# Gated cross-attention weighting with a ternary-weight quantised SiLU feed-forward block

A Trainium2 kernel in raw Bass, and a series of changes to it. Each change is traced through the code, then its result is given.

The kernel runs four batches of four 128-row tiles, and each of the five engines executes its own instruction stream, with a prologue, a `Fori(0, B - 1)` loop and a peeled tail. Normalised `x` multiplies the query-key scores, a masked softmax with its maximum subtracted is gated and added into `xb`, and the result goes through a feed-forward layer with int8-range activations and ternary weights. The tensor engine writes gate, up, transposed and down results into the PSUM tensors `pG`, `pU`, `pT`, `pD` and `pA`, which the scalar and vector engines evacuate. Buffers such as `hid`, `xm`, `xqT` and `silu_o` have two slots chosen by tile parity or chunk parity, while `hidT` and `pD` have one. Ordering between engines comes from semaphores with rising thresholds, and five of them start from `CREDIT`, which their waits include.

## The inputs

The reference program's inputs, by name, type and shape:

~~~text
x: float32 [4, 512, 512]
ctx_512: float32 [4, 512, 128]
mask_SxS2_bk1: bool [512, 512]
mask_BxS2_bf0: bool [4, 512]
g_xattn: float32 [1]
g_ffn: float32 [1]
L0_xattn_Wq: float32 [128, 128]
L0_xattn_bq: float32 [128]
L0_xattn_Wk: float32 [128, 128]
L0_xattn_bk: float32 [128]
L0_ffn_w_gate: float32 [2048, 512]
L0_ffn_w_up: float32 [2048, 512]
L0_ffn_w_down: float32 [512, 2048]
~~~

## The kernel

This version passes the check below.

~~~python
from contextlib import ExitStack
import numpy as np
import concourse.bass as bass
from concourse import mybir
F32 = mybir.dt.float32
F16 = mybir.dt.float16
BF16 = mybir.dt.bfloat16
U8 = mybir.dt.uint8
ALU = mybir.AluOpType
ACT = mybir.ActivationFunctionType
AX = mybir.AxisListType
P = 128
B, S, D = 4, 512, 512
H = 128
I = 2048
TILES = S // P
KD = D // P
KI = I // P
NC = I // 512
EPS_LN = 1e-5
EPS_Q = 1e-5
QMAX = 127.0
LOW = 1536.0
ROUND = 1.5 * 2.0 ** 23
MAGIC = ROUND + float(0x6600)
MASKED = -1.5e38
NEG = -3.4028234663852886e38
SCALING = float(H) ** -0.5
def flamingo_block(nc, x, ctxT, attn_mask, pad_mask, g_xattn, g_ffn, wqT, bq, wkT, bk,
                   w_gateT, w_upT, w_downT, out):
    stack = ExitStack()
    with stack:
        def sb(name, shape, dt=F32):
            return stack.enter_context(nc.sbuf_tensor(name, shape, dt))
        def pb(name, shape, dt=F32):
            return stack.enter_context(nc.psum_tensor(name, shape, dt))
        def sem(name):
            return stack.enter_context(nc.semaphore(name))
        stage_a = sb("stage_a", [P, NC, KD * 512])
        stage_b = sb("stage_b", [P, NC, KD * 512])
        gate_w = sb("gate_w", [P, NC, KD, 512], BF16)
        up_w = sb("up_w", [P, NC, KD, 512], BF16)
        down_w = sb("down_w", [P, NC, KD, 512], BF16)
        abs_part = sb("abs_part", [P, 3, NC])
        wscale = sb("wscale", [P, 3])
        wneg = sb("wneg", [P, 3])
        winv = sb("winv", [P, 3])
        wsum = sb("wsum", [P, 3])
        ws127 = sb("ws127", [P, 2])
        tanh_raw = sb("tanh_raw", [P, 2])
        tanh_g = sb("tanh_g", [P, 2])
        down_k = sb("down_k", [P, 1])
        down_t = sb("down_t", [P, 1])
        ones = sb("ones", [P, P])
        ident32 = sb("ident32", [P, P])
        ident = sb("ident", [P, P], F16)
        round_c = sb("round_c", [P, 1])
        magic_c = sb("magic_c", [P, 1])
        halves = sb("halves", [P, 2])
        wq_s = sb("wq_s", [P, H])
        wk_s = sb("wk_s", [P, H])
        bias_s = sb("bias_s", [P, 2])
        bqs = sb("bqs", [P, 1])
        ctx_s = sb("ctx_s", [P, S])
        qT = sb("qT", [P, S])
        kT = sb("kT", [P, S])
        attn_u8 = sb("attn_u8", [P, TILES, S], U8)
        pad_u8 = sb("pad_u8", [P, B, S], U8)
        attn_bias = sb("attn_bias", [P, TILES, S])
        pad_bias = sb("pad_bias", [P, B, S])
        mask_bias = sb("mask_bias", [P, 2, S])
        xa = sb("xa", [P, TILES, D])
        xb = sb("xb", [P, TILES, D])
        xn = sb("xn", [P, 2, D])
        probs = sb("probs", [P, TILES, S])
        st1 = sb("st1", [P, TILES, 6])
        mv1 = sb("mv1", [P, TILES, 2])
        negm1 = sb("negm1", [P, TILES])
        ve1 = sb("ve1", [P, TILES])
        rstd1 = sb("rstd1", [P, TILES])
        mx = sb("mx", [P, TILES])
        negmx = sb("negmx", [P, TILES])
        sums = sb("sums", [P, TILES])
        ssum = sb("ssum", [P, TILES])
        rsum = sb("rsum", [P, TILES])
        rgate = sb("rgate", [P, TILES])
        st2 = sb("st2", [P, TILES, 6])
        mv2 = sb("mv2", [P, 2, 2])
        ve2 = sb("ve2", [P, 2])
        sd2 = sb("sd2", [P, 2, 2])
        xm = sb("xm", [P, 2, D])
        am1 = sb("am1", [P, TILES])
        den1 = sb("den1", [P, TILES])
        rec1 = sb("rec1", [P, TILES])
        ninv1 = sb("ninv1", [P, 2])
        act_scale = sb("act_scale", [P, TILES, 2])
        rec_up = sb("rec_up", [P, TILES])
        xqT = sb("xqT", [P, 2, KD, P], BF16)
        silu_o = sb("silu_o", [P, 2, 512])
        hid = sb("hid", [P, 2, I])
        am2 = sb("am2", [P, TILES])
        den2 = sb("den2", [P, TILES])
        rec2 = sb("rec2", [P, TILES])
        inv2 = sb("inv2", [P, TILES])
        out_scale = sb("out_scale", [P, 2])
        hidT = sb("hidT", [P, KI, P], BF16)
        pG = [pb(f"pG{i}", [P, 512]) for i in range(2)]
        pU = [pb(f"pU{i}", [P, 512]) for i in range(2)]
        pT = [pb(f"pT{i}", [P, 8, P], F16) for i in range(2)]
        pD = pb("pD", [P, 512])
        pA = pb("pA", [P, 512])
        pA16 = pA[:, 0:256].bitcast(F16).rearrange("p (k t) -> p k t", k=KD)
        small_loaded = sem("small_loaded")
        wqk_loaded = sem("wqk_loaded")
        mask_loaded = sem("mask_loaded")
        ctx_loaded = sem("ctx_loaded")
        xa_loaded = [sem(f"xa_loaded{j}") for j in range(TILES)]
        xb_loaded = [sem(f"xb_loaded{j}") for j in range(TILES)]
        w_loaded = [sem(f"w_loaded{n}") for n in range(3 * NC)]
        stored = [sem(f"stored{j}") for j in range(TILES)]
        consts = sem("consts")
        ident_made = sem("ident_made")
        bias_made = sem("bias_made")
        tanh_done = sem("tanh_done")
        bqs_done = sem("bqs_done")
        abs_done = sem("abs_done")
        wsum_done = sem("wsum_done")
        wsum_read = sem("wsum_read")
        wscale_done = sem("wscale_done")
        wrecip_done = sem("wrecip_done")
        w_clipped = sem("w_clipped")
        w_rounded = sem("w_rounded")
        w_ready = sem("w_ready")
        down_k_step = sem("down_k_step")
        q_done = sem("q_done")
        k_done = sem("k_done")
        q_ready = sem("q_ready")
        k_ready = sem("k_ready")
        stats1_part = sem("stats1_part")
        stats1_done = sem("stats1_done")
        pool1_step = sem("pool1_step")
        xn_ready = sem("xn_ready")
        mask_ready = sem("mask_ready")
        score_done = sem("score_done")
        scored = sem("scored")
        masked = sem("masked")
        negmx_ready = sem("negmx_ready")
        exp_done = sem("exp_done")
        rsum_done = sem("rsum_done")
        rgate_ready = sem("rgate_ready")
        x2_ready = sem("x2_ready")
        stats2_part = sem("stats2_part")
        stats2_done = sem("stats2_done")
        pool2_step = sem("pool2_step")
        std_ready = sem("std_ready")
        xm_ready = sem("xm_ready")
        am1_done = sem("am1_done")
        den1_done = sem("den1_done")
        rec1_done = sem("rec1_done")
        ninv1_ready = sem("ninv1_ready")
        scale_ready = sem("scale_ready")
        rec_up_done = sem("rec_up_done")
        xq_ready = sem("xq_ready")
        xT_done = sem("xT_done")
        xqT_ready = sem("xqT_ready")
        gate_done = sem("gate_done")
        up_done = sem("up_done")
        silu_done = sem("silu_done")
        prod_done = sem("prod_done")
        am2_done = sem("am2_done")
        den2_done = sem("den2_done")
        rec2_done = sem("rec2_done")
        inv2_done = sem("inv2_done")
        oscale_done = sem("oscale_done")
        hid_ready = sem("hid_ready")
        hidT_done = sem("hidT_done")
        hidT_ready = sem("hidT_ready")
        down_done = sem("down_done")
        final_ready = sem("final_ready")
        CREDIT = 1
        def held(engine, value):
            return value if isinstance(value, int) else engine.snap(engine.to_reg(value))
        stages = [stage_a, stage_b, stage_a]
        ternary = [gate_w, up_w, down_w]
        w_dram = [w_gateT, w_upT, w_downT]
        block = stack.enter_context(nc.Block())
        @block.sync
        def _(sp):
            def load_xa(b, j):
                if not isinstance(b, int) or b > 0:
                    sp.wait_ge(xn_ready, TILES * b - TILES + j + 1)
                sp.dma_start(xa[:, j, :], x[b, j * P:(j + 1) * P, :]).then_inc(xa_loaded[j], 16)
            def load_xb(b, j):
                if not isinstance(b, int) or b > 0:
                    at = held(sp, 16 * b + (CREDIT if j == 3 else 0))
                    sp.wait_ge(consts, 5)
                    sp.wait_ge(stored[j], at)
                sp.dma_start(xb[:, j, :], x[b, j * P:(j + 1) * P, :]).then_inc(xb_loaded[j], 16)
            def load_ctx(b):
                if not isinstance(b, int) or b > 0:
                    sp.wait_ge(k_done, b)
                sp.dma_start(ctx_s[:, :], ctxT[b]).then_inc(ctx_loaded, 16)
            def store(b, j):
                at = held(sp, TILES * b + j + 1 + CREDIT)
                sp.wait_ge(consts, 5)
                sp.wait_ge(final_ready, at)
                sp.dma_start(out[b, j * P:(j + 1) * P, :], xb[:, j, :]).then_inc(stored[j], 16)
            def load_w(m, n):
                if m == 2:
                    sp.wait_ge(w_ready, n + 1)
                if m < 2:
                    src = w_dram[m].rearrange("(k p) n -> p k n", p=P)[:, :, n * 512:(n + 1) * 512]
                else:
                    src = w_dram[m].rearrange("(n k p) o -> n p k o", p=P, k=KD)[n]
                sp.dma_start(stages[m][:, n, :].rearrange("p (k n) -> p k n", k=KD), src)\
                  .then_inc(w_loaded[NC * m + n], 16)
            sp.sem_inc(stored[3], CREDIT)
            sp.dma_start(wq_s[:, :], wqT).then_inc(wqk_loaded, 16)
            sp.dma_start(wk_s[:, :], wkT).then_inc(wqk_loaded, 16)
            load_ctx(0)
            sp.dma_start(bias_s[:, 0:1], bq.rearrange("(p a) -> p a", a=1)).then_inc(small_loaded, 16)
            sp.dma_start(bias_s[:, 1:2], bk.rearrange("(p a) -> p a", a=1)).then_inc(small_loaded, 16)
            sp.dma_start(tanh_raw[:, 0:1], g_xattn.rearrange("(p a) -> p a", a=1).broadcast_to([P, 1]))\
              .then_inc(small_loaded, 16)
            sp.dma_start(tanh_raw[:, 1:2], g_ffn.rearrange("(p a) -> p a", a=1).broadcast_to([P, 1]))\
              .then_inc(small_loaded, 16)
            sp.dma_start(attn_u8[:, :, :], attn_mask.rearrange("(j p) t -> p j t", p=P))\
              .then_inc(mask_loaded, 16)
            sp.dma_start(pad_u8[:, :, :], pad_mask.rearrange("(a b) t -> a b t", a=1).broadcast_to([P, B, S]))\
              .then_inc(mask_loaded, 16)
            for j in range(TILES):
                load_xa(0, j)
            for n in range(NC):
                load_w(0, n)
            for j in range(3):
                load_xb(0, j)
            for n in range(NC):
                load_w(1, n)
            for n in range(NC):
                load_w(2, n)
            with sp.Fori(0, B - 1) as b:
                for j in range(TILES):
                    load_xa(b + 1, j)
                load_ctx(b + 1)
                at = held(sp, 16 * b + CREDIT)
                sp.wait_ge(consts, 5)
                sp.wait_ge(stored[3], at)
                sp.dma_start(xb[:, 3, :], x[b, 3 * P:4 * P, :]).then_inc(xb_loaded[3], 16)
                for j in range(TILES):
                    store(b, j)
                    if j < 3:
                        load_xb(b + 1, j)
            load_xb(B - 1, 3)
            for j in range(TILES):
                store(B - 1, j)
            for j in range(TILES):
                sp.wait_ge(stored[j], 16 * B + (CREDIT if j == 3 else 0))
        @block.gpsimd
        def _(pool):
            pool.memset(round_c[:, :], ROUND).then_inc(consts, 1)
            pool.memset(magic_c[:, :], MAGIC).then_inc(consts, 1)
            pool.memset(ones[:, :], 1.0).then_inc(consts, 1)
            pool.memset(halves[:, 0:1], 0.5).then_inc(consts, 1)
            pool.memset(halves[:, 1:2], -0.5).then_inc(consts, 1)
            pool.memset(ident32[:, :], 0.0).then_inc(ident_made, 1)
            pool.wait_ge(ident_made, 1)
            pool.affine_select(out=ident32[:, :], in_=ident32[:, :], compare_op=ALU.not_equal, fill=1.0,
                               base=0, pattern=[[-1, P]], channel_multiplier=1).then_inc(ident_made, 1)
            pool.wait_ge(ident_made, 2)
            pool.tensor_copy(ident[:, :], ident32[:, :]).then_inc(ident_made, 1)
            pool.wait_ge(mask_loaded, 32)
            pool.tensor_scalar(attn_bias[:, :, :], attn_u8[:, :, :], MASKED, 1.0, ALU.mult, ALU.mult)\
                .then_inc(bias_made, 1)
            pool.tensor_scalar(pad_bias[:, :, :], pad_u8[:, :, :], MASKED, 1.0, ALU.mult, ALU.mult)\
                .then_inc(bias_made, 1)
            pool.wait_ge(consts, 5)
            pool.wait_ge(bias_made, 2)
            def norm_x(b, j):
                t = TILES * b + j
                at = held(pool, t + 1)
                pool.wait_ge(consts, 5)
                pool.wait_ge(stats1_done, at)
                pool.tensor_scalar(ve1[:, j:j + 1], mv1[:, j, 1:2], EPS_LN, 1.0, ALU.add, ALU.mult)\
                    .then_inc(pool1_step, 1)
                pool.tensor_scalar(negm1[:, j:j + 1], mv1[:, j, 0:1], -1.0, 0.0, ALU.mult, ALU.add)\
                    .then_inc(pool1_step, 1)
                pool.wait_ge(pool1_step, 3 * t + 2)
                pool.tensor_tensor(rstd1[:, j:j + 1], ve1[:, j:j + 1], halves[:, 1:2], ALU.pow)\
                    .then_inc(pool1_step, 1)
                at = held(pool, 3 * t + 3)
                read = held(pool, t - 1)
                pool.wait_ge(consts, 5)
                pool.wait_ge(pool1_step, at)
                if not isinstance(b, int) or t >= 2:
                    pool.wait_ge(masked, read)
                pool.tensor_scalar(xn[:, j % 2, :], xa[:, j, :], negm1[:, j:j + 1], rstd1[:, j:j + 1],
                                   ALU.add, ALU.mult).then_inc(xn_ready, 1)
                pool.tensor_tensor(mask_bias[:, j % 2, :], attn_bias[:, j, :], pad_bias[:, b, :], ALU.add)\
                    .then_inc(mask_ready, 1)
            def std_x2(b, j):
                t = TILES * b + j
                at = held(pool, t + 1)
                pool.wait_ge(consts, 5)
                pool.wait_ge(stats2_done, at)
                pool.tensor_scalar(ve2[:, j % 2:j % 2 + 1], mv2[:, j % 2, 1:2], EPS_LN, 1.0, ALU.add, ALU.mult)\
                    .then_inc(pool2_step, 1)
                pool.wait_ge(pool2_step, t + 1)
                pool.tensor_tensor(sd2[:, j % 2, :], ve2[:, j % 2:j % 2 + 1].broadcast_to([P, 2]), halves[:, :], ALU.pow)\
                    .then_inc(std_ready, 1)
            for j in range(TILES):
                norm_x(0, j)
            std_x2(0, 0)
            std_x2(0, 1)
            with pool.Fori(0, B - 1) as b:
                std_x2(b, 2)
                norm_x(b + 1, 0)
                norm_x(b + 1, 1)
                std_x2(b, 3)
                norm_x(b + 1, 2)
                norm_x(b + 1, 3)
                std_x2(b + 1, 0)
                std_x2(b + 1, 1)
            std_x2(B - 1, 2)
            std_x2(B - 1, 3)
        @block.scalar
        def _(act):
            def weight_abs(m, n):
                act.wait_ge(w_loaded[NC * m + n], 16)
                act.activation(ternary[m][:, n, :, :].rearrange("p k n -> p (k n)"), stages[m][:, n, :], ACT.Abs,
                               accum_out=abs_part[:, m, n:n + 1]).then_inc(abs_done, 1)
            def weight_round(m, n):
                act.wait_ge(w_clipped, NC * m + n + 1)
                act.activation(stages[m][:, n, :], stages[m][:, n, :], ACT.Identity,
                               scale=winv[:, m:m + 1], bias=round_c[:, :]).then_inc(w_rounded, 1)
            def q_copy(b):
                act.wait_ge(q_done, b + 1)
                act.activation(qT[:, :], pA[:, :], ACT.Identity, scale=SCALING, bias=bqs[:, :]).then_inc(q_ready, 1)
            def k_copy(b):
                act.wait_ge(k_done, b + 1)
                act.activation(kT[:, :], pA[:, :], ACT.Identity, bias=bias_s[:, 1:2]).then_inc(k_ready, 1)
            def exps(b):
                act.wait_ge(negmx_ready, b + 1)
                for j in range(TILES):
                    act.activation(probs[:, j, :], probs[:, j, :], ACT.Exp, bias=negmx[:, j:j + 1],
                                   accum_out=sums[:, j:j + 1]).then_inc(exp_done, 1)
            def centre(b, j):
                t = TILES * b + j
                act.wait_ge(stats2_done, t + 1)
                if not isinstance(b, int) or t >= 2:
                    act.wait_ge(xT_done, t - 1)
                act.activation(xm[:, j % 2, :], xb[:, j, :], ACT.Identity, scale=-1.0,
                               bias=mv2[:, j % 2, 0:1]).then_inc(xm_ready, 1)
            def quantise_x(b, j):
                t = TILES * b + j
                act.wait_ge(ninv1_ready, t + 1)
                act.activation(xm[:, j % 2, :], xm[:, j % 2, :], ACT.Identity,
                               scale=ninv1[:, j % 2:j % 2 + 1], bias=magic_c[:, :]).then_inc(xq_ready, 1)
            def silu(b, j, n):
                t = TILES * b + j
                c = NC * t + n
                act.wait_ge(gate_done, c + 1)
                if n == 0:
                    act.wait_ge(scale_ready, t + 1)
                if not isinstance(b, int) or c >= 2:
                    act.wait_ge(prod_done, c - 1)
                act.activation(silu_o[:, n % 2, :], pG[n % 2][:, :], ACT.Silu,
                               scale=act_scale[:, j, 0:1]).then_inc(silu_done, 1)
            act.wait_ge(small_loaded, 64)
            act.activation(tanh_g[:, :], tanh_raw[:, :], ACT.Tanh).then_inc(tanh_done, 1)
            act.wait_ge(bqs_done, 1)
            q_copy(0)
            k_copy(0)
            for n in range(NC):
                weight_abs(0, n)
            exps(0)
            act.wait_ge(consts, 5)
            act.wait_ge(wrecip_done, 1)
            for n in range(NC):
                weight_round(0, n)
            centre(0, 0)
            quantise_x(0, 0)
            centre(0, 1)
            quantise_x(0, 1)
            for n in range(NC):
                weight_abs(1, n)
            act.wait_ge(wrecip_done, 2)
            weight_round(1, 0)
            for n in range(NC):
                if n < NC - 1:
                    weight_round(1, n + 1)
                silu(0, 0, n)
            for n in range(NC):
                weight_abs(2, n)
            act.wait_ge(wrecip_done, 3)
            for n in range(NC):
                weight_round(2, n)
            def turn(b, last):
                for j in range(TILES):
                    nxt = (b, j + 1) if j < TILES - 1 else (b + 1, 0)
                    quant = (b, j + 2) if j < 2 else (b + 1, j - 2)
                    more = not (last and j == TILES - 1)
                    if more:
                        silu(*nxt, 0)
                    if j == 0 and not last:
                        q_copy(b + 1)
                    if more:
                        silu(*nxt, 1)
                    if j == 0 and not last:
                        k_copy(b + 1)
                    if not last or j < 2:
                        centre(*quant)
                    if more:
                        silu(*nxt, 2)
                    if not last or j < 2:
                        quantise_x(*quant)
                    if more:
                        silu(*nxt, 3)
                    if j == 1 and not last:
                        exps(b + 1)
            with act.Fori(0, B - 1) as b:
                turn(b, False)
            turn(B - 1, True)
        @block.tensor
        def _(pe):
            def weight_sum(m):
                pe.wait_ge(abs_done, NC * (m + 1))
                pe.matmul(pD[:, 0:NC], ones[:, :], abs_part[:, m, :], start=True, stop=True)\
                  .then_inc(wsum_done, 1)
            def project(b, w, ready, done):
                pe.wait_ge(ctx_loaded, 16 * b + 16)
                pe.matmul(pA[:, :], w[:, :], ctx_s[:, :], start=True, stop=True).then_inc(done, 1)
            def scores(b, j):
                pe.matmul(pA[:, :], qT[:, j * P:(j + 1) * P], kT[:, :], start=True, stop=True)\
                  .then_inc(score_done, 1)
            def transpose_x(b, j):
                t = TILES * b + j
                pe.wait_ge(xq_ready, t + 1)
                halves16 = xm[:, j % 2, :].bitcast(F16).rearrange("p (c two) -> p c two", two=2)
                for k in range(KD):
                    ins = pe.transpose(pA16[:, k, :], halves16[:, k * P:(k + 1) * P, 0], ident[:, :])
                ins.then_inc(xT_done, 1)
            def gate_up(b, j, n):
                t = TILES * b + j
                c = NC * t + n
                if n == 0:
                    pe.wait_ge(xqT_ready, t + 1)
                first = isinstance(b, int) and c < 2
                if not first:
                    pe.wait_ge(silu_done, c - 1)
                for k in range(KD):
                    ins = pe.matmul(pG[n % 2][:, :], xqT[:, j % 2, k, :], gate_w[:, n, k, :],
                                    start=k == 0, stop=k == KD - 1)
                ins.then_inc(gate_done, 1)
                if isinstance(b, int) and b == 0 and j == 0:
                    pe.wait_ge(w_ready, NC + n + 1)
                if not first:
                    pe.wait_ge(prod_done, c - 1)
                for k in range(KD):
                    ins = pe.matmul(pU[n % 2][:, :], xqT[:, j % 2, k, :], up_w[:, n, k, :],
                                    start=k == 0, stop=k == KD - 1)
                ins.then_inc(up_done, 1)
            def transpose_hidden(b, j):
                t = TILES * b + j
                pe.wait_ge(hid_ready, t + 1)
                pe.wait_ge(hidT_ready, 2 * t + CREDIT)
                halves16 = hid[:, j % 2, :].bitcast(F16).rearrange("p (c two) -> p c two", two=2)
                for h in range(2):
                    for k in range(8):
                        c0 = (8 * h + k) * P
                        ins = pe.transpose(pT[h][:, k, :], halves16[:, c0:c0 + P, 0], ident[:, :])
                    ins.then_inc(hidT_done, 1)
            def down(b, j):
                t = TILES * b + j
                pe.wait_ge(final_ready, t + CREDIT)
                for h in range(2):
                    pe.wait_ge(hidT_ready, 2 * t + h + 1 + CREDIT)
                    for k in range(8 * h, 8 * h + 8):
                        ins = pe.matmul(pD[:, :], hidT[:, k, :], down_w[:, k // KD, k % KD, :],
                                        start=k == 0, stop=k == KI - 1)
                ins.then_inc(down_done, 1)
            pe.sem_inc(hidT_done, CREDIT)
            pe.sem_inc(down_done, CREDIT)
            pe.wait_ge(consts, 5)
            pe.wait_ge(ident_made, 3)
            pe.wait_ge(wqk_loaded, 32)
            project(0, wq_s, None, q_done)
            pe.wait_ge(q_ready, 1)
            project(0, wk_s, None, k_done)
            pe.wait_ge(k_ready, 1)
            for j in range(TILES):
                if j:
                    pe.wait_ge(scored, j)
                scores(0, j)
            weight_sum(0)
            pe.wait_ge(scored, TILES)
            transpose_x(0, 0)
            pe.wait_ge(xqT_ready, 1)
            transpose_x(0, 1)
            pe.wait_ge(wsum_read, 1)
            weight_sum(1)
            pe.wait_ge(w_ready, NC)
            for n in range(NC):
                gate_up(0, 0, n)
            pe.wait_ge(wsum_read, 2)
            weight_sum(2)
            pe.wait_ge(wsum_read, 3)
            def turn(b, last):
                for j in range(TILES):
                    nxt = (b, j + 1) if j < TILES - 1 else (b + 1, 0)
                    quant = (b, j + 2) if j < 2 else (b + 1, j - 2)
                    more = not (last and j == TILES - 1)
                    a = TILES * (b + 1)
                    if more:
                        gate_up(*nxt, 0)
                    if j == 0 and not last:
                        pe.wait_ge(xqT_ready, TILES * b + 2)
                        project(b + 1, wq_s, None, q_done)
                    if j == 1 and not last:
                        pe.wait_ge(xqT_ready, TILES * b + 3)
                        scores(b + 1, 2)
                    if more:
                        gate_up(*nxt, 1)
                    if j == 0 and not last:
                        pe.wait_ge(q_ready, b + 2)
                        project(b + 1, wk_s, None, k_done)
                    if j == 1 and not last:
                        pe.wait_ge(scored, a + 3)
                        scores(b + 1, 3)
                    transpose_hidden(b, j)
                    if more:
                        gate_up(*nxt, 2)
                    if j == 0 and not last:
                        pe.wait_ge(k_ready, b + 2)
                        scores(b + 1, 0)
                    if more:
                        gate_up(*nxt, 3)
                    if j == 0 and not last:
                        pe.wait_ge(scored, a + 1)
                        scores(b + 1, 1)
                    if not last or j < 2:
                        if j < 2 and not last:
                            pe.wait_ge(scored, a + 2 * j + 2)
                        else:
                            pe.wait_ge(xqT_ready, TILES * b + 2 + j)
                        transpose_x(*quant)
                    if j == 0:
                        pe.wait_ge(w_ready, 3 * NC)
                    down(b, j)
            with pe.Fori(0, B - 1) as b:
                turn(b, False)
            turn(B - 1, True)
        @block.vector
        def _(dve):
            def stats_x(b, j):
                t = TILES * b + j
                dve.wait_ge(xa_loaded[j], 16 * b + 16)
                dve.bn_stats(st1[:, j, :], xa[:, j, :]).then_inc(stats1_part, 1)
                at = held(dve, t + 1)
                dve.wait_ge(consts, 5)
                dve.wait_ge(stats1_part, at)
                dve.bn_aggr(mv1[:, j, :], st1[:, j, :]).then_inc(stats1_done, 1)
            def score(b, j):
                t = TILES * b + j
                dve.wait_ge(score_done, t + 1)
                dve.wait_ge(xn_ready, t + 1)
                dve.tensor_tensor(probs[:, j, :], pA[:, :], xn[:, j % 2, :], ALU.mult).then_inc(scored, 1)
                at = held(dve, t + 1)
                dve.wait_ge(consts, 5)
                dve.wait_ge(scored, at)
                dve.wait_ge(mask_ready, t + 1)
                dve.tensor_tensor_reduce(probs[:, j, :], probs[:, j, :], mask_bias[:, j % 2, :], 1.0, NEG,
                                         ALU.add, ALU.max, mx[:, j:j + 1]).then_inc(masked, 1)
            def negate_max(b):
                dve.wait_ge(masked, TILES * b + TILES)
                dve.wait_ge(exp_done, TILES * b)
                dve.tensor_scalar(negmx[:, :], mx[:, :], -1.0, None, ALU.mult).then_inc(negmx_ready, 1)
            def gate_sums(b):
                dve.wait_ge(exp_done, TILES * b + TILES)
                dve.scalar_tensor_tensor(ssum[:, :], mx[:, :], MASKED / 2, sums[:, :], ALU.is_gt, ALU.mult)\
                   .then_inc(rsum_done, 1)
                dve.wait_ge(rsum_done, 2 * b + 1)
                dve.reciprocal(rsum[:, :], ssum[:, :]).then_inc(rsum_done, 1)
                dve.wait_ge(rsum_done, 2 * b + 2)
                dve.tensor_scalar(rgate[:, :], rsum[:, :], tanh_g[:, 0:1], None, ALU.mult)\
                   .then_inc(rgate_ready, 1)
            def residual1(b, j):
                t = TILES * b + j
                dve.wait_ge(rgate_ready, b + 1)
                dve.wait_ge(xb_loaded[j], 16 * b + 16)
                dve.scalar_tensor_tensor(xb[:, j, :], probs[:, j, :], rgate[:, j:j + 1], xb[:, j, :],
                                         ALU.mult, ALU.add).then_inc(x2_ready, 1)
                dve.wait_ge(x2_ready, t + 1)
                dve.bn_stats(st2[:, j, :], xb[:, j, :]).then_inc(stats2_part, 1)
                at = held(dve, t + 1)
                dve.wait_ge(consts, 5)
                dve.wait_ge(stats2_part, at)
                dve.bn_aggr(mv2[:, j % 2, :], st2[:, j, :]).then_inc(stats2_done, 1)
            def inverse_x(b, j):
                t = TILES * b + j
                dve.wait_ge(xm_ready, t + 1)
                dve.tensor_reduce(am1[:, j:j + 1], xm[:, j % 2, :], AX.X, ALU.max, apply_absolute_value=True)\
                   .then_inc(am1_done, 1)
                dve.wait_ge(am1_done, t + 1)
                dve.wait_ge(std_ready, t + 1)
                dve.scalar_tensor_tensor(den1[:, j:j + 1], sd2[:, j % 2, 0:1], QMAX * EPS_Q, am1[:, j:j + 1],
                                         ALU.mult, ALU.add).then_inc(den1_done, 1)
                dve.wait_ge(den1_done, t + 1)
                dve.reciprocal(rec1[:, j:j + 1], den1[:, j:j + 1]).then_inc(rec1_done, 1)
                dve.wait_ge(rec1_done, t + 1)
                dve.tensor_scalar(ninv1[:, j % 2:j % 2 + 1], rec1[:, j:j + 1], -QMAX, None, ALU.mult)\
                   .then_inc(ninv1_ready, 1)
            def sum_scales(b, j):
                t = TILES * b + j
                dve.tensor_scalar(act_scale[:, j, :], ws127[:, :], den1[:, j:j + 1], sd2[:, j % 2, 1:2],
                                  ALU.mult, ALU.mult).then_inc(scale_ready, 1)
                dve.wait_ge(scale_ready, t + 1)
                dve.reciprocal(rec_up[:, j:j + 1], act_scale[:, j, 1:2]).then_inc(rec_up_done, 1)
            def copy_xT(b, j):
                t = TILES * b + j
                dve.wait_ge(xT_done, t + 1)
                if not isinstance(b, int) or t >= 2:
                    dve.wait_ge(up_done, NC * (t - 1))
                dve.tensor_scalar(xqT[:, j % 2, :, :], pA16, -LOW, None, ALU.add).then_inc(xqT_ready, 1)
            def product(b, j, n):
                t = TILES * b + j
                c = NC * t + n
                dve.wait_ge(up_done, c + 1)
                dve.wait_ge(silu_done, c + 1)
                if n == 0 and (not isinstance(b, int) or t >= 2):
                    dve.wait_ge(hidT_done, 2 * t - 2 + CREDIT)
                dve.tensor_tensor(hid[:, j % 2, n * 512:(n + 1) * 512], pU[n % 2][:, :], silu_o[:, n % 2, :],
                                  ALU.mult).then_inc(prod_done, 1)
            def quantise_hidden(b, j):
                t = TILES * b + j
                dve.wait_ge(prod_done, NC * (t + 1))
                dve.tensor_reduce(am2[:, j:j + 1], hid[:, j % 2, :], AX.X, ALU.max, apply_absolute_value=True)\
                   .then_inc(am2_done, 1)
                dve.wait_ge(am2_done, t + 1)
                dve.wait_ge(rec_up_done, t + 1)
                dve.scalar_tensor_tensor(den2[:, j:j + 1], rec_up[:, j:j + 1], QMAX * EPS_Q, am2[:, j:j + 1],
                                         ALU.mult, ALU.add).then_inc(den2_done, 1)
                dve.wait_ge(den2_done, t + 1)
                dve.reciprocal(rec2[:, j:j + 1], den2[:, j:j + 1]).then_inc(rec2_done, 1)
                dve.wait_ge(rec2_done, t + 1)
                dve.tensor_scalar(inv2[:, j:j + 1], rec2[:, j:j + 1], QMAX, None, ALU.mult).then_inc(inv2_done, 1)
                dve.wait_ge(inv2_done, t + 1)
                dve.tensor_scalar(hid[:, j % 2, :], hid[:, j % 2, :], inv2[:, j:j + 1], MAGIC, ALU.mult, ALU.add)\
                   .then_inc(hid_ready, 1)
            def scale_out(b, j):
                dve.tensor_scalar(out_scale[:, j % 2:j % 2 + 1], den2[:, j:j + 1], act_scale[:, j, 1:2],
                                  down_k[:, :], ALU.mult, ALU.mult).then_inc(oscale_done, 1)
            def copy_hiddenT(b, j, h):
                t = TILES * b + j
                dve.wait_ge(hidT_done, 2 * t + h + 1 + CREDIT)
                if h == 0:
                    dve.wait_ge(down_done, t + CREDIT)
                dve.tensor_scalar(hidT[:, 8 * h:8 * h + 8, :], pT[h][:, :, :], -LOW, None, ALU.add)\
                   .then_inc(hidT_ready, 1)
            def residual2(b, j):
                t = TILES * b + j
                dve.wait_ge(down_done, t + 1 + CREDIT)
                dve.wait_ge(oscale_done, t + 1)
                dve.scalar_tensor_tensor(xb[:, j, :], pD[:, :], out_scale[:, j % 2:j % 2 + 1], xb[:, j, :],
                                         ALU.mult, ALU.add).then_inc(final_ready, 1)
            def weight_scale(m):
                dve.wait_ge(wsum_done, m + 1)
                dve.tensor_reduce(wsum[:, m:m + 1], pD[:, 0:NC], AX.X, ALU.add).then_inc(wsum_read, 1)
                dve.wait_ge(wsum_read, m + 1)
                dve.tensor_scalar(wscale[:, m:m + 1], wsum[:, m:m + 1], 1.0 / (D * I), EPS_Q, ALU.mult, ALU.add)\
                   .then_inc(wscale_done, 1)
                dve.wait_ge(wscale_done, m + 1)
                dve.reciprocal(winv[:, m:m + 1], wscale[:, m:m + 1]).then_inc(wrecip_done, 1)
                dve.tensor_scalar(wneg[:, m:m + 1], wscale[:, m:m + 1], -1.0, None, ALU.mult)\
                   .then_inc(down_k_step, 1)
                dve.wait_ge(down_k_step, m + 1)
            def weight_clip(m, n):
                dve.tensor_scalar(stages[m][:, n, :], stages[m][:, n, :], wscale[:, m:m + 1], wneg[:, m:m + 1],
                                  ALU.min, ALU.max).then_inc(w_clipped, 1)
            def weight_ternary(m, n):
                dve.wait_ge(w_rounded, NC * m + n + 1)
                dve.tensor_scalar(ternary[m][:, n, :, :], stages[m][:, n, :].rearrange("p (k n) -> p k n", k=KD),
                                  -ROUND, None, ALU.add).then_inc(w_ready, 1)
            dve.sem_inc(hidT_ready, CREDIT)
            dve.sem_inc(final_ready, CREDIT)
            dve.wait_ge(small_loaded, 64)
            dve.tensor_scalar(bqs[:, :], bias_s[:, 0:1], SCALING, None, ALU.mult).then_inc(bqs_done, 1)
            for j in range(TILES):
                stats_x(0, j)
            for j in range(TILES):
                score(0, j)
            negate_max(0)
            weight_scale(0)
            for n in range(NC):
                weight_clip(0, n)
            dve.wait_ge(tanh_done, 1)
            gate_sums(0)
            residual1(0, 0)
            for n in range(NC):
                weight_ternary(0, n)
            residual1(0, 1)
            inverse_x(0, 0)
            inverse_x(0, 1)
            copy_xT(0, 0)
            copy_xT(0, 1)
            weight_scale(1)
            dve.tensor_scalar(ws127[:, :], wscale[:, 0:2], 1.0 / QMAX, None, ALU.mult).then_inc(down_k_step, 1)
            dve.wait_ge(down_k_step, 3)
            for n in range(NC):
                weight_clip(1, n)
            sum_scales(0, 0)
            sum_scales(0, 1)
            for n in range(NC):
                weight_ternary(1, n)
                if n:
                    product(0, 0, n - 1)
            product(0, 0, NC - 1)
            quantise_hidden(0, 0)
            dve.wait_ge(wsum_done, 3)
            dve.tensor_reduce(wsum[:, 2:3], pD[:, 0:NC], AX.X, ALU.add).then_inc(wsum_read, 1)
            dve.wait_ge(wsum_read, 3)
            dve.tensor_scalar(wscale[:, 2:3], wsum[:, 2:3], 1.0 / (D * I), EPS_Q, ALU.mult, ALU.add)\
               .then_inc(wscale_done, 1)
            dve.wait_ge(wscale_done, 3)
            dve.reciprocal(winv[:, 2:3], wscale[:, 2:3]).then_inc(wrecip_done, 1)
            dve.tensor_scalar(wneg[:, 2:3], wscale[:, 2:3], -1.0, None, ALU.mult).then_inc(down_k_step, 1)
            dve.tensor_scalar(down_t[:, :], wscale[:, 2:3], tanh_g[:, 1:2], None, ALU.mult).then_inc(down_k_step, 1)
            dve.wait_ge(down_k_step, 5)
            dve.tensor_scalar(down_k[:, :], down_t[:, :], 1.0 / QMAX, None, ALU.mult).then_inc(down_k_step, 1)
            dve.wait_ge(down_k_step, 6)
            for n in range(NC):
                weight_clip(2, n)
            for n in range(NC):
                weight_ternary(2, n)
            scale_out(0, 0)
            def turn(b, last):
                for j in range(TILES):
                    nxt = (b, j + 1) if j < TILES - 1 else (b + 1, 0)
                    quant = (b, j + 2) if j < 2 else (b + 1, j - 2)
                    more = not (last and j == TILES - 1)
                    q = not last or j < 2
                    if q:
                        residual1(*quant)
                    if more:
                        product(*nxt, 0)
                    if j == 1 and not last:
                        score(b + 1, 2)
                    if more:
                        product(*nxt, 1)
                    if j == 1 and not last:
                        score(b + 1, 3)
                        negate_max(b + 1)
                    if j == 0 and not last:
                        stats_x(b + 1, 0)
                        stats_x(b + 1, 1)
                    copy_hiddenT(b, j, 0)
                    copy_hiddenT(b, j, 1)
                    if q:
                        inverse_x(*quant)
                        sum_scales(*quant)
                    if more:
                        product(*nxt, 2)
                    if j == 0 and not last:
                        score(b + 1, 0)
                    if more:
                        product(*nxt, 3)
                    if j == 0 and not last:
                        score(b + 1, 1)
                    if q:
                        copy_xT(*quant)
                    if more:
                        quantise_hidden(*nxt)
                        scale_out(*nxt)
                    if j == 0 and not last:
                        stats_x(b + 1, 2)
                        stats_x(b + 1, 3)
                    residual2(b, j)
                    if j == 1 and not last:
                        gate_sums(b + 1)
            with dve.Fori(0, B - 1) as b:
                turn(b, False)
            turn(B - 1, True)
_INS = ["x", "ctx_512", "mask_SxS2_bk1", "mask_BxS2_bf0", "g_xattn", "g_ffn", "L0_xattn_Wq", "L0_xattn_bq",
        "L0_xattn_Wk", "L0_xattn_bk", "L0_ffn_w_gate", "L0_ffn_w_up", "L0_ffn_w_down"]
_TRANSPOSED = ("ctx_512", "L0_xattn_Wq", "L0_xattn_Wk", "L0_ffn_w_gate", "L0_ffn_w_up", "L0_ffn_w_down")
def kernel(**inputs):
    import concourse.bacc as bacc
    from concourse.bass_utils import run_bass_kernel_spmd
    nc = bacc.Bacc("TRN2", target_bir_lowering=False, num_devices=1)
    arrays, args = {}, []
    for name in _INS:
        a = np.asarray(inputs[name])
        if name in _TRANSPOSED:
            a = np.swapaxes(a, -1, -2)
        a = np.ascontiguousarray(a)
        arrays[f"in_{name}"] = a
        args.append(nc.dram_tensor(f"in_{name}", a.shape, mybir.dt.from_np(a.dtype), kind="ExternalInput").ap())
    out = nc.dram_tensor("out", (B, S, D), F32, kind="ExternalOutput").ap()
    x, ctx, am, pm, gx, gf, wq, bq, wk, bk, wg, wu, wd = args
    flamingo_block(nc, x, ctx, am, pm, gx, gf, wq, bq, wk, bk, wg, wu, wd, out)
    r = run_bass_kernel_spmd(nc, [arrays], core_ids=[0])
    return r.results[0]["out"]
~~~

## The check

Each version is built for the chip and then run in the instruction-level simulator with its race detector on. The run must end, and the outputs must be finite and agree with the reference within bounds. A version can fail by a data race (a PSUM bank conflict among them), a semaphore race, a deadlock, NaN or inf, wrong values, a read of memory that it has not written, or a refusal by the build. The simulator fills memory that was never written with NaN and refuses most reads of bytes that still belong to an earlier tile.

## Change 1, to the kernel above

~~~diff
--- before.py
+++ after.py
@@ -680,8 +680,6 @@
                 dve.wait_ge(w_rounded, NC * m + n + 1)
                 dve.tensor_scalar(ternary[m][:, n, :, :], stages[m][:, n, :].rearrange("p (k n) -> p k n", k=KD),
                                   -ROUND, None, ALU.add).then_inc(w_ready, 1)
-            dve.sem_inc(hidT_ready, CREDIT)
-            dve.sem_inc(final_ready, CREDIT)
             dve.wait_ge(small_loaded, 64)
             dve.tensor_scalar(bqs[:, :], bias_s[:, 0:1], SCALING, None, ALU.mult).then_inc(bqs_done, 1)
             for j in range(TILES):
@@ -792,6 +790,8 @@
         if name in _TRANSPOSED:
             a = np.swapaxes(a, -1, -2)
         a = np.ascontiguousarray(a)
+        if a.dtype == np.bool_:
+            a = a.view(np.uint8)
         arrays[f"in_{name}"] = a
         args.append(nc.dram_tensor(f"in_{name}", a.shape, mybir.dt.from_np(a.dtype), kind="ExternalInput").ap())
     out = nc.dram_tensor("out", (B, S, D), F32, kind="ExternalOutput").ap()
~~~

The change removes the vector engine's two opening `sem_inc` calls, which add `CREDIT` to `hidT_ready` and `final_ready`, and passes boolean inputs to the device as `uint8`. Two things are to be checked: whether the first `transpose_hidden` and `store` waits on `hidT_ready` and `final_ready` can be met by the increments that remain, and whether the viewed masks match the `attn_u8` and `pad_u8` loads.

`transpose_hidden(0, 0)` has t = 0, so `pe.wait_ge(hidT_ready, 2 * t + CREDIT)` asks for 1. The only increments left on `hidT_ready` are those of `copy_hiddenT`. `copy_hiddenT(0, 0, 0)` first waits for `hidT_done` >= 0 + 0 + 1 + 1 = 2. `pe.sem_inc(hidT_done, CREDIT)` supplies 1, and the second unit is attached to the last transpose of the first half, which stands behind the tensor engine's own wait. With `hidT_ready` at 0 and `hidT_done` at 1, each queue waits for the other.

`store(0, 0)` asks for `final_ready` >= 2, and `residual2` stands behind the stuck copy, so the sync queue stops as well. The lost unit of `final_ready` is a second fault: `down(0, 0)` asks for 1, while `residual2(0, 0)` needs that same `down` to bring `down_done` to 2. `down` follows `transpose_hidden` on the tensor queue, so the first circle is met first.

Boolean and `uint8` elements are both one byte, and `from_np(a.dtype)` is evaluated after the view, so the masks still match the `U8` tiles. The circle alone halts the program.

Verdict: it deadlocks.

Result: the version deadlocked.

~~~text
DeadlockException: Deadlock detected!
simulate(): machine quiescent with 39 timeline(s) still parked — deadlock:
  core 0 I-154: parked on SemWait { wait: SyncWait { sync_type: semaphore, id: 186, ant_name: Some("final_ready"), wait_mode: sem_ge_reg, wait_value: None, wait_reg: Some("SP_SP_tmp_147_snap_149") }, receive_overhead_ns: 0 }
  core 0 I-1836: parked on SemWait { wait: SyncWait { sync_type: semaphore, id: 183, ant_name: Some("hidT_done"), wait_mode: sem_ge_reg, wait_value: None, wait_reg: Some("DVE_tmp_1833") }, receive_overhead_ns: 11 }
  core 0 I-2390: parked on DeviceAcquire { device: Engine { engine: Pool, component: WAIT_STAGE }, role: OTHER, parts: DeviceParts { mask: 65535, mode: 0 } }
[cut]
~~~

## Change 2, to the kernel above

~~~diff
--- before.py
+++ after.py
@@ -177,7 +177,6 @@
         hidT_ready = sem("hidT_ready")
         down_done = sem("down_done")
         final_ready = sem("final_ready")
-        CREDIT = 1
         def held(engine, value):
             return value if isinstance(value, int) else engine.snap(engine.to_reg(value))
         stages = [stage_a, stage_b, stage_a]
@@ -192,7 +191,7 @@
                 sp.dma_start(xa[:, j, :], x[b, j * P:(j + 1) * P, :]).then_inc(xa_loaded[j], 16)
             def load_xb(b, j):
                 if not isinstance(b, int) or b > 0:
-                    at = held(sp, 16 * b + (CREDIT if j == 3 else 0))
+                    at = held(sp, 16 * b)
                     sp.wait_ge(consts, 5)
                     sp.wait_ge(stored[j], at)
                 sp.dma_start(xb[:, j, :], x[b, j * P:(j + 1) * P, :]).then_inc(xb_loaded[j], 16)
@@ -201,7 +200,7 @@
                     sp.wait_ge(k_done, b)
                 sp.dma_start(ctx_s[:, :], ctxT[b]).then_inc(ctx_loaded, 16)
             def store(b, j):
-                at = held(sp, TILES * b + j + 1 + CREDIT)
+                at = held(sp, TILES * b + j + 1)
                 sp.wait_ge(consts, 5)
                 sp.wait_ge(final_ready, at)
                 sp.dma_start(out[b, j * P:(j + 1) * P, :], xb[:, j, :]).then_inc(stored[j], 16)
@@ -214,7 +213,6 @@
                     src = w_dram[m].rearrange("(n k p) o -> n p k o", p=P, k=KD)[n]
                 sp.dma_start(stages[m][:, n, :].rearrange("p (k n) -> p k n", k=KD), src)\
                   .then_inc(w_loaded[NC * m + n], 16)
-            sp.sem_inc(stored[3], CREDIT)
             sp.dma_start(wq_s[:, :], wqT).then_inc(wqk_loaded, 16)
             sp.dma_start(wk_s[:, :], wkT).then_inc(wqk_loaded, 16)
             load_ctx(0)
@@ -242,7 +240,7 @@
                 for j in range(TILES):
                     load_xa(b + 1, j)
                 load_ctx(b + 1)
-                at = held(sp, 16 * b + CREDIT)
+                at = held(sp, 16 * b)
                 sp.wait_ge(consts, 5)
                 sp.wait_ge(stored[3], at)
                 sp.dma_start(xb[:, 3, :], x[b, 3 * P:4 * P, :]).then_inc(xb_loaded[3], 16)
@@ -254,7 +252,7 @@
             for j in range(TILES):
                 store(B - 1, j)
             for j in range(TILES):
-                sp.wait_ge(stored[j], 16 * B + (CREDIT if j == 3 else 0))
+                sp.wait_ge(stored[j], 16 * B)
         @block.gpsimd
         def _(pool):
             pool.memset(round_c[:, :], ROUND).then_inc(consts, 1)
@@ -462,7 +460,7 @@
             def transpose_hidden(b, j):
                 t = TILES * b + j
                 pe.wait_ge(hid_ready, t + 1)
-                pe.wait_ge(hidT_ready, 2 * t + CREDIT)
+                pe.wait_ge(hidT_ready, 2 * t)
                 halves16 = hid[:, j % 2, :].bitcast(F16).rearrange("p (c two) -> p c two", two=2)
                 for h in range(2):
                     for k in range(8):
@@ -471,15 +469,13 @@
                     ins.then_inc(hidT_done, 1)
             def down(b, j):
                 t = TILES * b + j
-                pe.wait_ge(final_ready, t + CREDIT)
+                pe.wait_ge(final_ready, t)
                 for h in range(2):
-                    pe.wait_ge(hidT_ready, 2 * t + h + 1 + CREDIT)
+                    pe.wait_ge(hidT_ready, 2 * t + h + 1)
                     for k in range(8 * h, 8 * h + 8):
                         ins = pe.matmul(pD[:, :], hidT[:, k, :], down_w[:, k // KD, k % KD, :],
                                         start=k == 0, stop=k == KI - 1)
                 ins.then_inc(down_done, 1)
-            pe.sem_inc(hidT_done, CREDIT)
-            pe.sem_inc(down_done, CREDIT)
             pe.wait_ge(consts, 5)
             pe.wait_ge(ident_made, 3)
             pe.wait_ge(wqk_loaded, 32)
@@ -627,7 +623,7 @@
                 dve.wait_ge(up_done, c + 1)
                 dve.wait_ge(silu_done, c + 1)
                 if n == 0 and (not isinstance(b, int) or t >= 2):
-                    dve.wait_ge(hidT_done, 2 * t - 2 + CREDIT)
+                    dve.wait_ge(hidT_done, 2 * t - 2)
                 dve.tensor_tensor(hid[:, j % 2, n * 512:(n + 1) * 512], pU[n % 2][:, :], silu_o[:, n % 2, :],
                                   ALU.mult).then_inc(prod_done, 1)
             def quantise_hidden(b, j):
@@ -651,14 +647,14 @@
                                   down_k[:, :], ALU.mult, ALU.mult).then_inc(oscale_done, 1)
             def copy_hiddenT(b, j, h):
                 t = TILES * b + j
-                dve.wait_ge(hidT_done, 2 * t + h + 1 + CREDIT)
+                dve.wait_ge(hidT_done, 2 * t + h + 1)
                 if h == 0:
-                    dve.wait_ge(down_done, t + CREDIT)
+                    dve.wait_ge(down_done, t)
                 dve.tensor_scalar(hidT[:, 8 * h:8 * h + 8, :], pT[h][:, :, :], -LOW, None, ALU.add)\
                    .then_inc(hidT_ready, 1)
             def residual2(b, j):
                 t = TILES * b + j
-                dve.wait_ge(down_done, t + 1 + CREDIT)
+                dve.wait_ge(down_done, t + 1)
                 dve.wait_ge(oscale_done, t + 1)
                 dve.scalar_tensor_tensor(xb[:, j, :], pD[:, :], out_scale[:, j % 2:j % 2 + 1], xb[:, j, :],
                                          ALU.mult, ALU.add).then_inc(final_ready, 1)
@@ -680,8 +676,6 @@
                 dve.wait_ge(w_rounded, NC * m + n + 1)
                 dve.tensor_scalar(ternary[m][:, n, :, :], stages[m][:, n, :].rearrange("p (k n) -> p k n", k=KD),
                                   -ROUND, None, ALU.add).then_inc(w_ready, 1)
-            dve.sem_inc(hidT_ready, CREDIT)
-            dve.sem_inc(final_ready, CREDIT)
             dve.wait_ge(small_loaded, 64)
             dve.tensor_scalar(bqs[:, :], bias_s[:, 0:1], SCALING, None, ALU.mult).then_inc(bqs_done, 1)
             for j in range(TILES):
~~~

The change removes `CREDIT`, the opening `sem_inc` calls that add it to five semaphores, and the term in the waits on them. Two things are to be checked: whether every wait on `stored[3]`, `hidT_done`, `hidT_ready`, `down_done` and `final_ready` still names the same event as before, and whether each wait whose first threshold becomes 0 has no earlier access to hold back.

Each of the five counters loses 1 at its start, and each wait on it loses 1. `stored[3]` gains 16 per store, so `16 * b` means b whole stores and the closing `16 * B` means four. `hidT_done` and `hidT_ready` gain 2 per tile: `2 * t + h + 1` is half h of tile t, and `2 * t - 2` in `product` is both halves of tile t - 2. `down_done` and `final_ready` gain 1 per tile, so t covers tiles 0 to t - 1, and `TILES * b + j + 1` in `store` is this tile's `residual2`. Every wait names its old event.

The thresholds that become 0 are first uses. At `transpose_hidden(0, 0)` no copy has read `pT`; at `copy_hiddenT(0, 0, 0)` no matmul has read `hidT`; at b = 0 nothing has stored `xb[:, 3, :]`; `product` at t = 1 is the first user of `hid[:, 1, :]`.

`down(0, 0)` does reuse `pD` after the weight sums. `pe.wait_ge(wsum_read, 3)` precedes the turns and counts the three reductions that read `pD`, so that access is ordered without `final_ready`.

Verdict: it passes the check.

Result: the version passed the check.

## Change 3, to the kernel above

~~~diff
--- before.py
+++ after.py
@@ -462,7 +462,7 @@
             def transpose_hidden(b, j):
                 t = TILES * b + j
                 pe.wait_ge(hid_ready, t + 1)
-                pe.wait_ge(hidT_ready, 2 * t + CREDIT)
+                pe.wait_ge(hidT_ready, 2 * t)
                 halves16 = hid[:, j % 2, :].bitcast(F16).rearrange("p (c two) -> p c two", two=2)
                 for h in range(2):
                     for k in range(8):
~~~

The change lowers by `CREDIT` the threshold on `hidT_ready` in `transpose_hidden`, while `hidT_ready` still starts from `CREDIT`. Two things are to be checked: whether `copy_hiddenT` has finished reading `pT[1]` for the previous tile before the new transposes write it, and whether the wait in the preceding `down` on the tensor queue already requires both of that tile's copies.

`hidT_ready` starts at 1 and gains 1 per `copy_hiddenT`, two per tile. The threshold 2t is therefore reached after 2t - 1 copies. For tile t - 1, copy number 2t - 1 reads `pT[0]` and copy number 2t reads `pT[1]`. The wait in `transpose_hidden` by itself covers the reader of `pT[0]` and leaves the reader of `pT[1]` open. At t = 0 the threshold is 0 and nothing has read `pT`.

In every step of `turn`, `transpose_hidden(b, j)` comes before `down(b, j)`, so `down` of tile t - 1 stands ahead of `transpose_hidden` of tile t, across loop trips too. With h = 1 that `down` waits for 2(t - 1) + 1 + 1 + `CREDIT` = 2t + 1, which is the initial unit and all 2t copies. For t = 1 this is 3: both copies of tile 0 are complete.

A transpose is a matmul, and the Trainium skill's page "TensorE: Matmul & The Clock Gate" states that matmuls start and complete in program order. The new transposes therefore start after the matmuls behind that wait, and `pT[1]` has been read before it is rewritten.

Verdict: it passes the check.

Result: the version passed the check.

## Change 4, to the kernel above

~~~diff
--- before.py
+++ after.py
@@ -627,7 +627,7 @@
                 dve.wait_ge(up_done, c + 1)
                 dve.wait_ge(silu_done, c + 1)
                 if n == 0 and (not isinstance(b, int) or t >= 2):
-                    dve.wait_ge(hidT_done, 2 * t - 2 + CREDIT)
+                    dve.wait_ge(hidT_done, 2 * t - 2)
                 dve.tensor_tensor(hid[:, j % 2, n * 512:(n + 1) * 512], pU[n % 2][:, :], silu_o[:, n % 2, :],
                                   ALU.mult).then_inc(prod_done, 1)
             def quantise_hidden(b, j):
~~~

The change lowers by `CREDIT` the threshold on `hidT_done` in `product`, while `hidT_done` still starts from `CREDIT`. Two things are to be checked: whether both halves of `transpose_hidden` for the tile two earlier have read `hid[:, j % 2, :]` before `product` overwrites it, and whether an earlier `copy_hiddenT` on the vector queue has already waited for the second half.

`hidT_done` starts at 1 and gains 1 per half in `transpose_hidden`, two per tile. `product` for tile t writes `hid[:, j % 2, :]`, last read by the transposes of tile t - 2, whose halves are numbers 2t - 3 and 2t - 2. With the initial unit, both are proved by a count of 2t - 1. The lowered threshold 2t - 2 proves only the first. At t = 1 in the loop it is 0, and `hid[:, 1, :]` has no earlier reader.

On the vector queue, the step of `turn` for tile t - 2 holds `copy_hiddenT(b, j, 1)`, which waits for `hidT_done` >= 2(t - 2) + 1 + 1 + `CREDIT` = 2t - 1. `product` for tile t is issued in the following step, the one for tile t - 1, where `nxt` is tile t. The stream runs in order through the four values of j and across the back edge, so this wait has been met before that `product` issues.

For t = 2, `product` asks for 2, while `copy_hiddenT(0, 0, 1)` has already asked for 3. Both halves of tile 0 have therefore been read before slot 0 of `hid` is overwritten.

Verdict: it passes the check.

Result: the version passed the check.

## Change 5, on top of change 3

~~~diff
--- before.py
+++ after.py
@@ -254,7 +254,7 @@
             for j in range(TILES):
                 store(B - 1, j)
             for j in range(TILES):
-                sp.wait_ge(stored[j], 16 * B + (CREDIT if j == 3 else 0))
+                sp.wait_ge(stored[j], 16 * B)
         @block.gpsimd
         def _(pool):
             pool.memset(round_c[:, :], ROUND).then_inc(consts, 1)
~~~

The change makes the closing sync waits ask for `16 * B` on every `stored[j]`, while `stored[3]` still receives `CREDIT` at the start. Two things are to be checked: whether `16 * B` on `stored[3]` can be reached only after the whole last store of `xb[:, 3, :]` has landed, and whether anything else holds the end of the program until `out` is fully written.

`sp.sem_inc(stored[3], CREDIT)` sets `stored[3]` to 1, and the four calls `store(b, 3)` add 16 each. Three of them bring it to 49, and `store(B - 1, 3)` takes it from 49 to 65. The closing wait asks for 64, which stands for 15 of the last store's 16 units. The Trainium skill's page on DMA says the units come from engines that finish independently and that only the full increment means the data has landed. `stored[0]`, `stored[1]` and `stored[2]` have no initial unit, so 64 is complete for them.

The sync function has no line after these waits. `final_ready` is awaited inside `store` before the DMA is issued, and `load_xb(B - 1, 3)` waited for 16 * 3 + 1 = 49, which covers the three earlier stores only. The waits on the other `stored[j]` count other DMAs, and completion is not FIFO per issuing engine. No other engine waits on `stored[3]`.

The wait can therefore be met part-way through the last store, and the program can end while some of `out[3, 384:512, :]` has yet to land.

Verdict: it fails with a semaphore race.

Result: the version failed with a semaphore race.

~~~text
SemaphoreRace: SP (I-2344) waits for semaphore $127 stored3 >= 64, which can be met part-way through SP (I-218) (incremented it to 65): on hardware the wait may pass before all of it has landed.
~~~

## Change 6, on top of change 2

~~~diff
--- before.py
+++ after.py
@@ -41,6 +41,7 @@
         gate_w = sb("gate_w", [P, NC, KD, 512], BF16)
         up_w = sb("up_w", [P, NC, KD, 512], BF16)
         down_w = sb("down_w", [P, NC, KD, 512], BF16)
+        abs_scratch = sb("abs_scratch", [P, 2048], BF16)
         abs_part = sb("abs_part", [P, 3, NC])
         wscale = sb("wscale", [P, 3])
         wneg = sb("wneg", [P, 3])
@@ -324,7 +325,7 @@
         def _(act):
             def weight_abs(m, n):
                 act.wait_ge(w_loaded[NC * m + n], 16)
-                act.activation(ternary[m][:, n, :, :].rearrange("p k n -> p (k n)"), stages[m][:, n, :], ACT.Abs,
+                act.activation(abs_scratch[:, :], stages[m][:, n, :], ACT.Abs,
                                accum_out=abs_part[:, m, n:n + 1]).then_inc(abs_done, 1)
             def weight_round(m, n):
                 act.wait_ge(w_clipped, NC * m + n + 1)
@@ -591,7 +592,7 @@
                 dve.wait_ge(consts, 5)
                 dve.wait_ge(stats2_part, at)
                 dve.bn_aggr(mv2[:, j % 2, :], st2[:, j, :]).then_inc(stats2_done, 1)
-            def inverse_x(b, j):
+            def scales_x(b, j):
                 t = TILES * b + j
                 dve.wait_ge(xm_ready, t + 1)
                 dve.tensor_reduce(am1[:, j:j + 1], xm[:, j % 2, :], AX.X, ALU.max, apply_absolute_value=True)\
@@ -605,8 +606,6 @@
                 dve.wait_ge(rec1_done, t + 1)
                 dve.tensor_scalar(ninv1[:, j % 2:j % 2 + 1], rec1[:, j:j + 1], -QMAX, None, ALU.mult)\
                    .then_inc(ninv1_ready, 1)
-            def sum_scales(b, j):
-                t = TILES * b + j
                 dve.tensor_scalar(act_scale[:, j, :], ws127[:, :], den1[:, j:j + 1], sd2[:, j % 2, 1:2],
                                   ALU.mult, ALU.mult).then_inc(scale_ready, 1)
                 dve.wait_ge(scale_ready, t + 1)
@@ -692,17 +691,15 @@
             for n in range(NC):
                 weight_ternary(0, n)
             residual1(0, 1)
-            inverse_x(0, 0)
-            inverse_x(0, 1)
-            copy_xT(0, 0)
-            copy_xT(0, 1)
             weight_scale(1)
             dve.tensor_scalar(ws127[:, :], wscale[:, 0:2], 1.0 / QMAX, None, ALU.mult).then_inc(down_k_step, 1)
             dve.wait_ge(down_k_step, 3)
             for n in range(NC):
                 weight_clip(1, n)
-            sum_scales(0, 0)
-            sum_scales(0, 1)
+            scales_x(0, 0)
+            scales_x(0, 1)
+            copy_xT(0, 0)
+            copy_xT(0, 1)
             for n in range(NC):
                 weight_ternary(1, n)
                 if n:
@@ -749,8 +746,7 @@
                     copy_hiddenT(b, j, 0)
                     copy_hiddenT(b, j, 1)
                     if q:
-                        inverse_x(*quant)
-                        sum_scales(*quant)
+                        scales_x(*quant)
                     if more:
                         product(*nxt, 2)
                     if j == 0 and not last:
@@ -786,6 +782,8 @@
         if name in _TRANSPOSED:
             a = np.swapaxes(a, -1, -2)
         a = np.ascontiguousarray(a)
+        if a.dtype == np.bool_:
+            a = a.view(np.uint8)
         arrays[f"in_{name}"] = a
         args.append(nc.dram_tensor(f"in_{name}", a.shape, mybir.dt.from_np(a.dtype), kind="ExternalInput").ap())
     out = nc.dram_tensor("out", (B, S, D), F32, kind="ExternalOutput").ap()
~~~

The change sends `weight_abs` output to `abs_scratch`, merges `inverse_x` and `sum_scales` into `scales_x`, runs it after `weight_scale(1)` in the prologue, and views boolean inputs as `uint8`. Two things are to be checked: whether `wsum_done` for `weight_scale(1)` can arrive without `ninv1_ready` or `xqT_ready` from the moved calls, and whether `abs_scratch` fits in SBUF and tolerates rewriting without a wait.

`weight_scale(1)` waits for `wsum_done` >= 2 and now precedes `scales_x(0, 0)` on the vector queue. On the tensor queue `weight_sum(1)` stands behind `transpose_x(0, 0)`, which waits for `xq_ready` >= 1. `quantise_x(0, 0)` raises that after `ninv1_ready` >= 1, which `scales_x(0, 0)` is the first to raise. The scalar queue also issues `weight_abs(1, n)` after that wait. This closes a circle: vector waits for tensor, tensor for scalar, scalar for vector.

`abs_scratch` takes 2048 * 2 bytes, 4 KiB per partition, and the printed tensors with it come to about 207 of the roughly 208 KiB usable. `weight_abs(0, 0)` and `weight_abs(0, 1)` both write all of `abs_scratch`, where the earlier code wrote a separate slice of `ternary[m]` for each n. Between them stands only `act.wait_ge(w_loaded[NC * m + n], 16)`, which counts a DMA; the scalar engine never waits on `abs_done`.

The second write is unordered against the first, which the check counts as a data race. Nothing reads `abs_scratch`, so a chip would not be harmed by it. These calls follow `k_copy(0)` and precede `quantise_x(0, 0)`, so the race is met before the circle.

Verdict: it fails with a data race.

Result: the version failed with a data race.

~~~text
RaceCondition: Single-core race (core 0)
WRITE(abs_scratch) without proper synchronization with prior op WRITE(abs_scratch) which is Activation instruction #4, but this WRITE is only synchronized with Activation instructions through #2.
Prior Instruction I-464 : ACT Activation wait:S[w_loaded0]>=16 out=[dt.bfloat16@abs_scratch_set:[[2048, 128], [1, 2048]], dt.float32@abs_part_set:[[12, 128], [1, 1]]] in=[dt.float32@stage_a_set:[[8192, 128], [1, 2048]], 0, 1, 0] func=ActivationFunctionType.Abs  update:S[abs_done]++1
Current Instruction I-466 : ACT Activation wait:S[w_loaded1]>=16 out=[dt.bfloat16@abs_scratch_set:[[2048, 128], [1, 2048]], dt.float32@abs_part_set+1:[[12, 128], [1, 1]]] in=[dt.float32@stage_a_set+2048:[[8192, 128], [1, 2048]], 0, 1, 0] func=ActivationFunctionType.Abs  update:S[abs_done]++1
~~~

## Change 7, to the kernel above

~~~diff
--- before.py
+++ after.py
@@ -471,9 +471,9 @@
                     ins.then_inc(hidT_done, 1)
             def down(b, j):
                 t = TILES * b + j
-                pe.wait_ge(final_ready, t + CREDIT)
+                pe.wait_ge(final_ready, t)
                 for h in range(2):
-                    pe.wait_ge(hidT_ready, 2 * t + h + 1 + CREDIT)
+                    pe.wait_ge(hidT_ready, 2 * t + h + 1)
                     for k in range(8 * h, 8 * h + 8):
                         ins = pe.matmul(pD[:, :], hidT[:, k, :], down_w[:, k // KD, k % KD, :],
                                         start=k == 0, stop=k == KI - 1)
~~~

The change lowers by `CREDIT` the thresholds on `final_ready` and `hidT_ready` in `down`, while both semaphores still start from `CREDIT`. Two things are to be checked: whether `residual2` for the previous tile has finished reading `pD` before the first matmul overwrites it, and whether each half of `hidT` has been written by its `copy_hiddenT` before the matmuls of that half read it.

`final_ready` starts at 1 and gains 1 per `residual2`, so the threshold t omits `residual2` of tile t - 1. Up to t = 14, `gate_up(*nxt, 2)` stands before `down` and waits on `prod_done` for `product(*nxt, 0)`, which the strict FIFO vector queue runs after that `residual2`. At t = 15 there is no `nxt`, and the first matmul can overwrite `pD` before it is read. That is a second fault.

`hidT_ready` starts at 1 and gains 2 per tile. With h = 0 the threshold 2t + 1 is met by the initial unit and the 2t copies of earlier tiles, with none of tile t. Up to t = 13, `transpose_x(*quant)` precedes `down`; its `xq_ready` depends on `ninv1_ready` from `inverse_x(*quant)`, queued on the vector engine after both copies.

In the last turn at j = 2, t = 14, `quant` is dropped. The remaining waits reach `prod_done` 62, which is `product(3, 3, 1)`, issued before `copy_hiddenT(3, 2, 0)`. The `hidT_ready` threshold is 29 = 1 + 28, already met, so the matmul with k = 0 reads `hidT` with no order behind its write. Tile 14 comes before tile 15, so this race is met first.

Verdict: it fails with a data race.

Result: the version failed with a data race.

~~~text
RaceCondition: Single-core race (core 0)
READ(hidT) without proper synchronization with prior op WRITE(hidT) which is DVE instruction #491, but this READ is only synchronized with DVE instructions through #490.
Prior Instruction I-2312 : DVE TensorScalarPtr wait:S[down_done]>=15 out=[dt.bfloat16@hidT_set:[[2048, 128], [1, 1024]]] in=[dt.float16@pT0_set:[[1024, 128], [1, 1024]], -1536] op0=AluOpType.add reverse0=False op1=AluOpType.bypass reverse1=False apply_transpose=False is_tensor_scalar_addr=False is_scalar_tensor_tensor=False is_tensor_tensor_scan=False negate_second_output=False  update:S[hidT_ready]++1
[cut]
~~~
